# A change to a kernel

A Trainium2 kernel in Tile. Each change is traced through the code before it is run; then its result is given, and at the end why.

## The inputs

From the reference program:

~~~python
kernel_name = 'mk_cond_resid_d4_seqx_r4_21c2b9'
~~~

The reference program's inputs, by name, type and shape:

~~~text
x: float32 [8, 256, 512]
cond_2048: float32 [8, 512]
L0_cond_Wq: float32 [256, 256]
L0_cond_Wo: float32 [256, 256]
L1_cond_W_emb: float32 [512, 1024]
L1_cond_b_emb: float32 [1024]
L1_cond_g_norm: float32 [512]
L1_cond_W_qkv: float32 [512, 1536]
L1_cond_g_q: float32 [32]
L1_cond_g_k: float32 [32]
L1_cond_W_out: float32 [512, 512]
L2_cond_coupling: float32 [512, 512]
L2_cond_bias: float32 [512]
L3_cond_W_ih: float32 [512, 1536]
L3_cond_W_hh: float32 [512, 1536]
L3_cond_b_ih: float32 [1536]
L3_cond_b_hh: float32 [1536]
~~~

## The kernel

This version passes the check below.

~~~python
import math
from contextlib import ExitStack
import concourse.bass as bass
from concourse import mybir
from concourse.masks import make_identity
from concourse._compat import with_exitstack
F32 = mybir.dt.float32
AF = mybir.ActivationFunctionType
ALU = mybir.AluOpType
AX = mybir.AxisListType
PSUM = bass.MemoryType.PSUM
P = 128
B, T, D = 8, 256, 512
NJ = D // P
def attention(ctx, tc, cst, x, cond, wqT, woT, w_emb, b_emb, g_norm, w_qkv, g_q, g_k, w_out, follow):
    nc = tc.nc
    ident = cst["ident"]
    condT = cst["condT"]
    NEG = 1e30
    EPS = 1e-6
    DH = 32
    SC = 1.0 / math.sqrt(DH)
    U = 8
    wp = ctx.enter_context(tc.tile_pool(name="a_w", bufs=1))
    big = ctx.enter_context(tc.tile_pool(name="a_big", bufs=1))
    two = ctx.enter_context(tc.tile_pool(name="a_two", bufs=2))
    sm = ctx.enter_context(tc.tile_pool(name="a_sm", bufs=6))
    first = ExitStack()
    fone = first.enter_context(tc.tile_pool(name="a_fone", bufs=1, side="right"))
    ftwo = first.enter_context(tc.tile_pool(name="a_ftwo", bufs=2, side="right"))
    ps_s = ctx.enter_context(tc.tile_pool(name="a_ps_s", bufs=6, space=PSUM))
    ps_c = ctx.enter_context(tc.tile_pool(name="a_ps_c", bufs=1, space=PSUM))
    def bank(shape, name):
        return ps_s.tile(shape, F32, tag="s", name=name)
    def line(name):
        return sm.tile([P, D], F32, tag="line", name=name, bufs=6)
    dram = ctx.enter_context(tc.tile_pool(name="a_dram", bufs=1, space=bass.MemoryType.DRAM))
    x2d = {}
    xs, mks = {}, {}
    def load(b):
        xs[b] = two.tile([P, 2, D], F32, tag="x", name=f"x_{b}", bufs=5)
        nc.sync.dma_start(xs[b], x[b].rearrange("(k p) t -> p k t", p=P))
        mks[b] = fone.tile([P, D], F32, tag="mk", name=f"mk_{b}", bufs=2)
        nc.sync.dma_start(mks[b], cond[b].partition_broadcast(P))
    wq_sb = fone.tile([P, 2, 256], F32, name="wq_sb")
    with tc.manual_schedule():
        nc.sync.dma_start(wq_sb, wqT.rearrange("(k p) e -> p k e", p=P))
        load(0)
        cst["rest"]()
        vec = wp.tile([12, P], F32, name="vec")
        nc.sync.dma_start(vec[0:8, :], b_emb.rearrange("(f p) -> f p", p=P))
        nc.sync.dma_start(vec[8:12, :], g_norm.rearrange("(f p) -> f p", p=P))
        gq_sb = wp.tile([P, 1], F32, name="gq_sb")
        gk_sb = wp.tile([P, 1], F32, name="gk_sb")
        for i in range(4):
            nc.sync.dma_start(gq_sb[32 * i : 32 * i + 32, :], g_q.unsqueeze(1))
            nc.sync.dma_start(gk_sb[32 * i : 32 * i + 32, :], g_k.unsqueeze(1))
        wemb = [
            two.tile([P, 2 * D], F32, tag=tag, name=f"wemb_{k}", bufs=bufs)
            for k, (tag, bufs) in enumerate((("qT", 1), ("kT", 1), ("vt", 2), ("vt", 2)))
        ]
        for k in range(NJ):
            nc.sync.dma_start(wemb[k], w_emb[k * P : (k + 1) * P, :])
        load(1)
        wo_sb = fone.tile([P, 2, 256], F32, name="wo_sb")
        nc.sync.dma_start(wo_sb, woT.rearrange("(k p) e -> p k e", p=P))
    wqkv_sb = wp.tile([P, NJ, 3 * D], F32, name="wqkv_sb")
    wout_sb = wp.tile([P, NJ, D], F32, name="wout_sb")
    def load_weights():
        nc.sync.dma_start(wqkv_sb, w_qkv.rearrange("(k p) f -> p k f", p=P))
        nc.sync.dma_start(wout_sb, w_out.rearrange("(k p) f -> p k f", p=P))
    gqs = wp.tile([P, 1], F32, name="gqs")
    mhalf = wp.tile([P, 16], F32, name="mhalf")
    nc.vector.memset(mhalf, -0.5)
    ones = wp.tile([P, P], F32, name="ones")
    nc.vector.memset(ones, 1.0)
    negT = wp.tile([P, NJ, B], F32, name="negT")
    nc.vector.tensor_scalar(negT, condT, NEG, -NEG, ALU.mult, ALU.add)
    mxp0 = [fone.tile([P, NJ, P], F32, name=f"mxp0_{i}") for i in range(2)]
    mxp1 = wp.tile([P, 2, P], F32, name="mxp1")
    for t in (*mxp0, mxp1):
        nc.vector.memset(t, 0.0)
    G = wp.tile([P, NJ, B], F32, name="G")
    shift = wp.tile([P, NJ, B], F32, name="shift")
    vecT = wp.tile([P, 12], F32, name="vecT")
    ssT = wp.tile([P, 8, B], F32, name="ssT")
    def modulation():
        nc.vector.tensor_scalar_mul(gqs, gq_sb, SC)
        pv = bank([P, 28], "pvs")
        nc.tensor.transpose(pv, cst["vecs"], ident[0:28, 0:28])
        nc.vector.tensor_copy(cst["vecS"], pv)
        pv = bank([P, 12], "pv")
        nc.tensor.transpose(pv, vec, ident[0:12, 0:12])
        nc.vector.tensor_copy(vecT, pv)
        pe = bank([P, 8, B], "pe")
        for f in range(8):
            for k in range(NJ):
                nc.tensor.matmul(
                    pe[:, f, :],
                    lhsT=wemb[k][:, f * P : (f + 1) * P],
                    rhs=condT[:, k, :],
                    start=(k == 0),
                    stop=(k == NJ - 1),
                )
        nc.vector.tensor_tensor(ssT, pe, vecT[:, 0:8].unsqueeze(2).to_broadcast([P, 8, B]), ALU.add)
        nc.vector.tensor_scalar_add(G, ssT[:, 0:NJ, :], 1.0)
        nc.vector.tensor_tensor(G, G, vecT[:, 8:12].unsqueeze(2).to_broadcast([P, NJ, B]), ALU.mult)
        nc.vector.tensor_copy(shift, ssT[:, NJ:8, :])
    def add_identity():
        for c in range(NJ):
            nc.vector.tensor_add(wout_sb[:, c, c * P : (c + 1) * P], wout_sb[:, c, c * P : (c + 1) * P], ident)
    def values(pc, half, v, exs):
        for k in range(2 * len(exs)):
            for h in range(4):
                nc.tensor.matmul(
                    pc[32 * h : 32 * h + 32, half, :],
                    lhsT=v(k, h) if half == 0 else ones[:, 0:DH],
                    rhs=exs[k // 2][h][:, k % 2, :],
                    start=(k == 0),
                    stop=(k == 2 * len(exs) - 1),
                )
    def weigh(pc, out, n):
        r = sm.tile([P, 256], F32, tag="r", name=f"r_{n}", bufs=2)
        nc.vector.reciprocal(r, pc[:, 1, :])
        nc.vector.tensor_mul(out, pc[:, 0, :], r)
    qms, qtoks, means, scs, bcs, pc0s, ctxTs = {}, {}, {}, {}, {}, {}, {}
    def project(b, e):
        if e == 0:
            qms[b] = ftwo.tile([P, 2, D], F32, tag="qm", name=f"qm_{b}")
            qtoks[b] = ftwo.tile([P, NJ, 256], F32, tag="qtok", name=f"qtok_{b}")
        ps = bank([P, D], f"psq_{b}_{e}")
        for k in range(2):
            nc.tensor.matmul(
                ps, lhsT=wq_sb[:, k, e * P : (e + 1) * P], rhs=xs[b][:, k, :], start=(k == 0), stop=(k == 1)
            )
        nc.vector.tensor_mul(qms[b][:, e, :], ps, mks[b])
        qt = line(f"qt_{b}_{e}")
        means[b, e] = sm.tile([P, 1], F32, tag="mean", name=f"mean_{b}_{e}")
        nc.scalar.activation(qt, ps, AF.Identity, accum_out=means[b, e])
        nc.gpsimd.tensor_scalar_mul(means[b, e], means[b, e], -1.0 / D)
        return qt
    def project_out(b, e, qt):
        pt = bank([P, NJ, P], f"ptq_{b}_{e}")
        for c in range(NJ):
            nc.tensor.transpose(pt[:, c, :], qt[:, c * P : (c + 1) * P], ident)
        nc.scalar.copy(qtoks[b][:, :, e * P : (e + 1) * P], pt)
    def scores0(b, e, kc):
        qm = qms[b]
        ss = [bank([P, D], f"s0_{b}_{e}_{kc}_{h}") for h in range(4)]
        for h in range(4):
            r = 32 * h
            nc.tensor.matmul(
                ss[h], lhsT=qm[r : r + 32, e, kc * P : (kc + 1) * P], rhs=qm[r : r + 32, e, :], start=True, stop=True
            )
        sc = ftwo.tile([P, 4, D], F32, tag="sc", name=f"sc_{b}_{e}_{kc}", bufs=7)
        for h in range(4):
            nc.scalar.copy(sc[:, h, :], ss[h])
        scs[b, e, kc] = sc
    def maxima0(b, e, qc):
        nc.vector.tensor_reduce(
            mxp0[e].rearrange("p q (h i) -> p q h i", i=32)[:, qc, :, 0], scs[b, e, qc], AX.X, ALU.max
        )
    def rows0(b, e):
        pt = bank([P, NJ, P], f"pm0_{b}_{e}")
        for qc in range(NJ):
            nc.tensor.transpose(pt[:, qc, :], mxp0[e][:, qc, :], ident)
        mrow = ftwo.tile([P, D], F32, tag="mrow", name=f"mrow0_{b}_{e}", bufs=1)
        nc.scalar.copy(mrow, pt.rearrange("p q n -> p (q n)"))
        bc = bcs[b, e] = ftwo.tile([P, 4, D], F32, tag="bc", name=f"bc_{b}_{e}", bufs=1)
        row = dram.tile([4, D], F32, tag="row", name=f"row_{b}_{e}", bufs=2)
        nc.sync.dma_start(row, mrow.rearrange("(h i) n -> h i n", i=32)[:, 0, :])
        nc.sync.dma_start(bc, row.rearrange("h n -> (h n)").partition_broadcast(P).rearrange("p (h n) -> p h n", h=4))
    def weights0(b, e, kc):
        sc = scs[b, e, kc]
        nc.vector.tensor_sub(sc, sc, bcs[b, e])
        nc.scalar.activation(sc, sc, AF.Exp, bias=negT[:, kc, b : b + 1], scale=SC)
    def values0(b, e, kc):
        if kc == 0:
            if e == 0:
                ctxTs[b] = fone.tile([P, 2, D], F32, tag="ctxT", name=f"ctxT_{b}")
            pc0s[b, e] = [ps_c.tile([P, D], F32, tag=f"c{i}", name=f"pc0_{b}_{e}_{i}") for i in range(2)]
        sc = scs.pop((b, e, kc))
        for half in range(2):
            for h in range(4):
                o = e * P + h * DH
                nc.tensor.matmul(
                    pc0s[b, e][half][32 * h : 32 * h + 32, :],
                    lhsT=qtoks[b][:, kc, o : o + DH] if half == 0 else ones[:, 0:DH],
                    rhs=sc[:, h, :],
                    start=(kc == 0),
                    stop=(kc == NJ - 1),
                )
    def weigh0(b, e):
        fill = ftwo.tile([P, D], F32, tag="fill", name=f"fill_{b}_{e}", bufs=1)
        nc.gpsimd.tensor_scalar(fill, mks[b], -1.0, means[b, e], ALU.add, ALU.mult)
        cx = ctxTs[b][:, e, :]
        pv, pn = pc0s[b, e]
        for i in range(2):
            t = slice(256 * i, 256 * i + 256)
            r = sm.tile([P, 256], F32, tag="r", name=f"r_0_{b}_{e}_{i}", bufs=2)
            nc.vector.reciprocal(r, pn[:, t])
            nc.vector.scalar_tensor_tensor(cx[:, t], r, 1e30, pv[:, t], ALU.min, ALU.mult)
        nc.gpsimd.tensor_tensor(cx, cx, mks[b], ALU.mult)
        nc.gpsimd.tensor_tensor(cx, cx, fill, ALU.add)
    def masked_out(b):
        for m in range(2):
            ps = bank([P, D], f"pso_{b}_{m}")
            for k in range(2):
                nc.tensor.matmul(
                    ps, lhsT=wo_sb[:, k, m * P : (m + 1) * P], rhs=ctxTs[b][:, k, :], start=(k == 0), stop=(k == 1)
                )
            nc.vector.tensor_add(xs[b][:, m, :], ps, xs[b][:, m, :])
    xhs, xnTs, qTs, kTs, vts, mrows1, exs1, oTs = {}, {}, {}, {}, {}, {}, {}, {}
    def normalize(b):
        ss = sm.tile([P, 2], F32, tag="ss", name=f"ss_{b}")
        xh = [line(f"xh_{b}_{m}") for m in range(2)]
        for m in range(2):
            nc.scalar.activation(xh[m], xs[b][:, m, :], AF.Square, accum_out=ss[:, m : m + 1])
        rr = sm.tile([P, 2], F32, tag="rr", name=f"rr_{b}")
        nc.gpsimd.tensor_scalar(rr, ss, 1.0 / D, EPS, ALU.mult, ALU.add)
        nc.gpsimd.tensor_tensor(rr, rr, mhalf[:, 0:2], ALU.pow)
        for m in range(2):
            nc.scalar.activation(xh[m], xs[b][:, m, :], AF.Copy, scale=rr[:, m : m + 1])
        xhs[b] = xh
    def modulate(b):
        xnT = xnTs[b] = big.tile([P, NJ, 256], F32, tag="xnT", name=f"xnT_{b}")
        xh = xhs[b]
        for c2 in range(2):
            pt = bank([P, 2, 256], f"ptx_{b}_{c2}")
            for i in range(2):
                c = 2 * c2 + i
                for m in range(2):
                    nc.tensor.transpose(pt[:, i, m * P : (m + 1) * P], xh[m][:, c * P : (c + 1) * P], ident)
            for i in range(2):
                c = 2 * c2 + i
                nc.scalar.activation(
                    xnT[:, c, :], pt[:, i, :], AF.Identity, bias=shift[:, c, b : b + 1], scale=G[:, c, b : b + 1]
                )
    def qkv(b, part, m):
        n = f"{b}_{m}_{part}"
        ps = bank([P, D], f"psqkv_{n}")
        for c in range(NJ):
            nc.tensor.matmul(
                ps,
                lhsT=xnTs[b][:, c, m * P : (m + 1) * P],
                rhs=wqkv_sb[:, c, part * D : (part + 1) * D],
                start=(c == 0),
                stop=(c == NJ - 1),
            )
        if part == 2:
            if m == 0:
                vts[b] = two.tile([P, 2, D], F32, tag="vt", name=f"vt_{b}", bufs=2)
            nc.scalar.copy(vts[b][:, m, :], ps)
            return None
        sq = line(f"sq_{n}")
        nc.scalar.activation(sq, ps, AF.Square)
        qr = line(f"qr_{n}")
        nc.scalar.copy(qr, ps)
        return sq, qr
    def qkv_norm(b, part, m, sq, qr):
        n = f"{b}_{m}_{part}"
        s16 = sm.tile([P, 16], F32, tag="s16", name=f"s16_{n}")
        nc.vector.tensor_reduce(s16, sq.rearrange("p (h d) -> p h d", d=DH), AX.X, ALU.add)
        r16 = sm.tile([P, 16], F32, tag="r16", name=f"r16_{n}")
        nc.gpsimd.tensor_scalar(r16, s16, 1.0 / DH, EPS, ALU.mult, ALU.add)
        nc.gpsimd.tensor_tensor(r16, r16, mhalf[:, 0:16], ALU.pow)
        nc.gpsimd.tensor_tensor(
            qr.rearrange("p (h d) -> p h d", d=DH),
            qr.rearrange("p (h d) -> p h d", d=DH),
            r16.unsqueeze(2).to_broadcast([P, 16, DH]),
            ALU.mult,
        )
    def qkv_out(b, part, m, qr):
        pt = bank([P, NJ, P], f"ptqk_{b}_{m}_{part}")
        for c in range(NJ):
            nc.tensor.transpose(pt[:, c, :], qr[:, c * P : (c + 1) * P], ident)
        ts, tag, g = ((qTs, "qT", gqs), (kTs, "kT", gk_sb))[part]
        if m == 0:
            ts[b] = two.tile([P, NJ, 256], F32, tag=tag, name=f"{tag}_{b}", bufs=1)
        nc.scalar.activation(ts[b][:, :, m * P : (m + 1) * P], pt, AF.Copy, scale=g)
    def maxima1(b, c):
        qT, kT = qTs[b], kTs[b]
        ss = [bank([P, 2, 256], f"n1_{b}_{c}_{h}") for h in range(4)]
        for qc in range(2):
            for h in range(4):
                r = 32 * h
                nc.tensor.matmul(
                    ss[h][:, qc, :],
                    lhsT=qT[r : r + 32, c, qc * P : (qc + 1) * P],
                    rhs=kT[r : r + 32, c, :],
                    start=True,
                    stop=True,
                )
        for h in range(4):
            nc.vector.tensor_reduce(mxp1[:, :, 32 * h], ss[h], AX.X, ALU.max)
    def rows1(b, c):
        pt = bank([P, 2, P], f"pm1_{b}_{c}")
        for qc in range(2):
            nc.tensor.transpose(pt[:, qc, :], mxp1[:, qc, :], ident)
        mrows1[b, c] = two.tile([P, 256], F32, tag="mrow1", name=f"mrow1_{b}_{c}")
        nc.scalar.activation(mrows1[b, c], pt.rearrange("p q n -> p (q n)"), AF.Copy, scale=-1.0)
    def weights1(b, c):
        qT, kT, mrow = qTs[b], kTs[b], mrows1[b, c]
        ss = [bank([P, 2, 256], f"s1_{b}_{c}_{h}") for h in range(4)]
        for i in range(2):
            for h in range(4):
                r = 32 * h
                nc.tensor.matmul(
                    ss[h][:, i, :],
                    lhsT=kT[r : r + 32, c, i * P : (i + 1) * P],
                    rhs=qT[r : r + 32, c, :],
                    start=True,
                    stop=False,
                )
            for h in range(4):
                r = 32 * h
                nc.tensor.matmul(
                    ss[h][:, i, :], lhsT=ones[r : r + 1, :], rhs=mrow[r : r + 1, :], start=False, stop=True
                )
        exs1[b, c] = []
        for h in range(4):
            ex = sm.tile([P, 2, 256], F32, tag="ex1", name=f"ex1_{b}_{c}_{h}", bufs=4)
            nc.scalar.activation(ex, ss[h], AF.Exp)
            exs1[b, c].append(ex)
    def values1(b, c):
        if c == 0:
            oTs[b] = big.tile([P, NJ, 256], F32, tag="oT", name=f"oT_{b}")
        pc = bank([P, 2, 256], f"pc1_{b}_{c}")
        for half in range(2):
            values(pc, half, lambda k, h: vts[b][:, k, c * P + h * DH : c * P + (h + 1) * DH], [exs1[b, c]])
        weigh(pc, oTs[b][:, c, :], f"1_{b}_{c}")
    def modulated_out(b, m):
        n = f"{b}_{m}"
        ps = bank([P, D], f"psx2_{n}")
        for c in range(NJ):
            nc.tensor.matmul(
                ps, lhsT=oTs[b][:, c, m * P : (m + 1) * P], rhs=wout_sb[:, c, :], start=(c == 0), stop=(c == NJ - 1)
            )
        x2 = line(f"x2_{n}")
        nc.vector.tensor_tensor(
            x2.rearrange("p (m j i) -> p j m i", j=NJ, m=NJ),
            ps.rearrange("p (j m i) -> p j m i", j=NJ, m=NJ),
            xs[b][:, m, :].rearrange("p (j m i) -> p j m i", j=NJ, m=NJ),
            ALU.add,
        )
        return x2
    def modulated_turn(b, m, x2):
        pt = bank([P, NJ, P], f"ptx2_{b}_{m}")
        for j in range(NJ):
            nc.tensor.transpose(pt[:, j, :], x2[:, j * P : (j + 1) * P], ident)
        if "x2T" in cst:
            nc.scalar.copy(cst["x2T"][:, :, b, m * P : (m + 1) * P], pt)
            return
        o = line(f"x2o_{b}_{m}")
        nc.scalar.copy(o, pt.rearrange("p j n -> p (j n)"))
        x2d[b, m] = dram.tile([P, D], F32, name=f"x2d_{b}_{m}")
        nc.sync.dma_start(x2d[b, m], o)
    PARTS = ((2, 0), (2, 1), (1, 0), (1, 1), (0, 0), (0, 1))
    norms, parts, HEADS, OUT = [], {}, [], []
    for b in range(B):
        per = 2 if b >= B - 2 else 1
        norms.append(U * b + U + (2 if b == B - 1 else 3))
        start = norms[b] + (2 if b != B - 2 else 3)
        for i, part in enumerate(PARTS):
            parts.setdefault(start + i // per, []).append((b, *part))
        HEADS.append(start + len(PARTS) // per)
        OUT.append((HEADS[b] + 6, HEADS[b] + (8 if per == 1 else 7)))
    def at(g, rel, n=1):
        b, r = divmod(g - rel, U)
        return (b, r) if 0 <= b < B and r < n else None
    def heads(g, rel):
        for b in range(B):
            if 0 <= g - HEADS[b] - rel < NJ:
                return b, g - HEADS[b] - rel
        return None
    left = {}
    def leave(kind):
        for key in [k for k in left if k[0] == kind]:
            yield *key[1:], left.pop(key)
    with tc.manual_schedule():
        for g in range(-5, OUT[-1][1] + 2):
            if a := at(g, -4, U):
                scores0(a[0], a[1] // 4, a[1] % 4)
            if a := at(g, 2, U):
                values0(a[0], a[1] // 4, a[1] % 4)
            for a in leave("qt"):
                project_out(*a)
            if g == OUT[-1][1] + 1:
                cst["soon"]()
            for a in leave("x2"):
                modulated_turn(*a)
            if g - 1 in norms:
                modulate(norms.index(g - 1))
            if a := at(g, 1, U):
                weights0(a[0], a[1] // 4, a[1] % 4)
            if (a := at(g, 2, U)) and a[1] % 4 == 3:
                weigh0(a[0], a[1] // 4)
            if a := at(g, -5, 2):
                left["qt", a[0], a[1]] = project(*a)
            if a := at(g, U + 2):
                masked_out(a[0])
            if g == 1:
                modulation()
            if g == U:
                add_identity()
            if g in norms:
                normalize(norms.index(g))
            made = [(part, qkv(*part)) for part in parts.get(g, ())]
            for a in leave("qkv"):
                qkv_out(*a)
            for b in range(B):
                if g in OUT[b]:
                    m = OUT[b].index(g)
                    left["x2", b, m] = modulated_out(b, m)
            for part, lines in made:
                if lines:
                    qkv_norm(*part, *lines)
                    left["qkv", *part] = lines[1]
            if a := heads(g, 1):
                rows1(*a)
            a, a1 = at(g, -4, U), heads(g, 0)
            last = a and a[1] % 4 == 3
            if last:
                maxima0(a[0], a[1] // 4, 3)
            if a1:
                maxima1(*a1)
            if a2 := heads(g, 2):
                values1(*a2)
            if a2 := heads(g, 1):
                weights1(*a2)
            if a and not last:
                maxima0(a[0], a[1] // 4, a[1] % 4)
            if last:
                rows0(a[0], a[1] // 4)
            if (a2 := at(g, -7)) and a2[0] > 1:
                load(a2[0])
            if g == -1:
                load_weights()
            if g == U * B + 2:
                first.close()
                follow()
                for (b, m), d in x2d.items():
                    nc.sync.dma_start(
                        cst["x2T"][:, :, b, m * P : (m + 1) * P], d.rearrange("p (j n) -> p j n", j=NJ)
                    )
def scan_weights(pool, nc, cT, w_ih, w_hh):
    tiles = []
    for name, w in (("cT", cT), ("wih", w_ih), ("whh", w_hh)):
        t = pool.tile([P, NJ, w.shape[1]], F32, name=f"{name}_sb")
        for j in range(NJ):
            nc.sync.dma_start(t[32 * j : 32 * j + 32], w.rearrange("(j m i) n -> j i m n", j=NJ, m=NJ)[j])
        tiles.append(t if w.shape[1] == D else t.rearrange("p m (g n) -> p m g n", n=D))
    return tiles
def scans(ctx, tc, cst, bias, b_ih, b_hh, x2T, out):
    nc = tc.nc
    condS = cst["condS"]
    DT, EPSL, ALPHA, BETA, CLAMP = 0.01, 0.08, 0.7, 0.8, 20.0
    A1, A2, A6 = 0.5 * DT, DT, DT / 6.0
    OFF = ALPHA / BETA
    aE = A1 * EPSL
    LM = aE * BETA
    IC = (A1, A1, A2, A6)
    LIN = (1.0 + A1, A1, A2, 1.0 / 3.0 + A6)
    CUB = tuple(c / 3.0 for c in IC)
    WP = (
        -A1,
        -A1 + A1 * LM,
        -A2 + A2 * LM * (1.0 - LM),
        -A6 + A6 * 2.0 * LM * (1.0 - LM + LM * LM),
    )
    EQ = (
        (),
        (1.0 - A1 * aE,),
        (1.0 + A2 * LM * aE, -A2 * aE),
        (
            -1.0 / 3.0 - A6 * 2.0 * LM * LM * aE,
            1.0 / 3.0 + A6 * 2.0 * LM * aE,
            2.0 / 3.0 - A6 * 2.0 * aE,
        ),
    )
    PP = 1.0 - A6 * EPSL * BETA * (
        1.0 + 2.0 * (1.0 - LM) + 2.0 * (1.0 - LM + LM * LM) + 1.0 - 2.0 * LM * (1.0 - LM + LM * LM)
    )
    PQ = (
        A6 * EPSL * (1.0 - BETA * (2.0 * aE - 2.0 * LM * aE + 2.0 * LM * LM * aE)),
        A6 * EPSL * (2.0 - BETA * (2.0 * aE - 2.0 * LM * aE)),
        A6 * EPSL * (2.0 - BETA * 2.0 * aE),
        A6 * EPSL,
    )
    wp = ctx.enter_context(tc.tile_pool(name="s_w", bufs=1))
    st = ctx.enter_context(tc.tile_pool(name="s_st", bufs=3))
    tmp = ctx.enter_context(tc.tile_pool(name="s_tmp", bufs=3))
    chp = ctx.enter_context(tc.tile_pool(name="s_ch", bufs=4))
    two = ctx.enter_context(tc.tile_pool(name="s_two", bufs=2))
    psp = ctx.enter_context(tc.tile_pool(name="s_ps", bufs=1, space=PSUM))
    def rows(j):
        return slice(32 * j, 32 * j + 32)
    cT_sb, wih_sb, whh_sb = cst["weights"]
    vecT = cst["vecS"]
    US = (A1, A1, A2, A6)
    stt = nc.vector.scalar_tensor_tensor
    TS = 4
    LAG = 2 * TS - 1
    US_CH = 16
    HM = NJ // 2
    us, x3T = {}, {}
    def tanh_half(src, half, n):
        tT = tmp.tile([P, HM, B], F32, tag=f"tT{half}", name=f"tT{half}_{n}")
        nc.scalar.activation(tT, src[:, half * HM : (half + 1) * HM, :], AF.Tanh)
        return tT
    q, tT = condS, cst["tanh"]
    ic_ps = [psp.tile([P, P], F32, name=f"ic{i}") for i in range(2)]
    for t in ic_ps:
        nc.vector.memset(t, 0.0)
    ubias = wp.tile([P, 4, NJ], F32, name="ubias")
    for s in range(4):
        nc.vector.tensor_scalar(ubias[:, s, :], vecT[:, 0:NJ], US[s], -US[s] * OFF, ALU.mult, ALU.add)
    p = st.tile([P, NJ, B], F32, tag="p", name="p_init")
    nc.vector.tensor_scalar_add(p, condS, -OFF)
    W = tmp.tile([P, 5, NJ, B], F32, tag="W", name="W_init")
    for s in range(4):
        stt(W[:, s], p, WP[s], ubias[:, s, :].unsqueeze(2).to_broadcast([P, NJ, B]), ALU.mult, ALU.add)
    nc.vector.tensor_scalar_mul(W[:, 4], p, PP)
    for s in range(4):
        stt(W[:, s], x2T[:, :, :, 0], US[s], W[:, s], ALU.mult, ALU.add)
    pg_ps = psp.tile([P, P], F32, name="pg")
    gi_ps = psp.tile([P, 3, P], F32, name="gi")
    idle_ps = psp.tile([P, P], F32, name="idle")
    hqs = psp.tile([P, 2, NJ, B], F32, name="hqs")
    sqmm = psp.tile([P, 2, 2, NJ, B], F32, name="sqmm")
    own = psp.tile([P, 8, NJ, B], F32, name="own")
    tr, nn1, tn, hm = (own[:, i] for i in range(4))
    pgt = own[:, 4:8].rearrange("p m a b -> p m (a b)")
    hzs = [wp.tile([P, NJ, 120], F32, name=f"hz{i}") for i in range(3)]
    gbias = wp.tile([P, 12, 32], F32, name="gbias")
    gis = [wp.tile([P, 16, 32], F32, name=f"gis{i}") for i in range(3)]
    def gru_init(part):
        if part < 3:
            nc.gpsimd.memset(hzs[part], 0.0)
        if part == 3:
            nc.gpsimd.tensor_copy(state3(hzs[0]), condS.unsqueeze(2).to_broadcast([P, NJ, 3, B]))
        if part in (4, 5, 6):
            nc.gpsimd.tensor_copy(
                gis[part - 4][:, 8:12, :], vecT[:, NJ + 20 : NJ + 24].unsqueeze(2).to_broadcast([P, 4, 32])
            )
        if part in (7, 8, 9):
            g = 4 * (part - 7)
            nc.gpsimd.tensor_copy(
                gbias[:, g : g + 4, :], vecT[:, NJ + g : NJ + g + 4].unsqueeze(2).to_broadcast([P, 4, 32])
            )
        if part in (7, 8):
            nc.gpsimd.tensor_tensor(
                gbias[:, g : g + 4, :],
                gbias[:, g : g + 4, :],
                vecT[:, NJ + 12 + g : NJ + 16 + g].unsqueeze(2).to_broadcast([P, 4, 32]),
                ALU.add,
            )
    def state3(hz):
        return hz.rearrange("p k (g x) -> p k g x", x=40)[:, :, :, 0:B]
    def drive(c, s, m):
        if (s, m) == (0, 0):
            us[c] = two.tile([P, US_CH, 4, NJ, B], F32, tag="us", name=f"us_{c}")
        nc.scalar.activation(
            us[c][:, :, s, m, :].rearrange("p t b -> p b t"),
            x2T[:, m, :, c * US_CH : (c + 1) * US_CH],
            AF.Identity,
            bias=ubias[:, s, m : m + 1],
            scale=US[s],
        )
    def scaled(x, coefs):
        c = tmp.tile([P, 4, NJ, B], F32, tag="cx", name="cx", bufs=4)[:, 0 : len(coefs)]
        for i, f in enumerate(coefs):
            nc.scalar.activation(c[:, i], x, AF.Copy, scale=f)
        return c
    def linear_p(t, pt):
        x = tmp.tile([P, 5, NJ, B], F32, tag="W", name=f"W_{t}")
        c = scaled(pt, WP)
        nc.gpsimd.tensor_tensor(x[:, 0:4], c, us[t // US_CH][:, t % US_CH], ALU.add)
        nc.scalar.activation(x[:, 4], pt, AF.Copy, scale=PP)
        return x
    def take(i, x):
        c = scaled(x, [EQ[s][i] for s in range(i + 1, 4)] + [PQ[i]])
        nc.gpsimd.tensor_tensor(W[:, i + 1 : 5], W[:, i + 1 : 5], c, ALU.add)
    def coupling(tT, ps):
        for k in range(NJ):
            for j in range(NJ):
                nc.tensor.matmul(
                    ps[32 * j : 32 * j + B, :],
                    lhsT=tT[k // HM][:, k % HM, :],
                    rhs=cT_sb[:, k, j * P : (j + 1) * P],
                    start=(k == 0),
                    stop=(k == NJ - 1),
                )
    INPUTS = (((0, 0, 3), (1, 0, 1)), ((1, 1, 3), (2, 0, 2)), ((2, 2, 3), (3, 0, 3)), ())
    def input_gates(c, part):
        for k, g0, g1 in INPUTS[part]:
            for j in range(NJ):
                nc.tensor.matmul(
                    gi_ps[rows(j), g0:g1, :],
                    lhsT=x3T[c][:, k, :],
                    rhs=wih_sb[:, k, g0:g1, j * P : (j + 1) * P],
                    start=(k == 0),
                    stop=(k == NJ - 1),
                )
    def input_gate_out(c, g):
        x = tmp.tile([P, NJ, 32], F32, tag="git", name=f"git_{c}_{g}", bufs=2)
        nc.vector.transpose(x.rearrange("p m n -> p (m n)"), gi_ps[:, g, :])
        d = 4 * g if g < 2 else 12
        nc.gpsimd.tensor_tensor(gis[c % 3][:, d : d + 4, :], x, gbias[:, 4 * g : 4 * g + 4, :], ALU.add)
    FILL = ((), ((0, 0, 2),), ((0, 2, 3), (1, 0, 3), (2, 0, 1)), ((2, 1, 3), (3, 0, 3)))
    def gru_products(tau, s):
        for k, g0, g1 in FILL[s]:
            for g in range(g0, g1):
                for j in range(NJ):
                    nc.tensor.matmul(
                        pg_ps[rows(j), :],
                        lhsT=hzs[tau % 3][:, k, 32 * g : 32 * g + 32],
                        rhs=whh_sb[:, k, g, j * P : (j + 1) * P],
                        start=((k, g) == (0, 0)),
                        stop=((k, g) == (NJ - 1, 2)),
                    )
    gru = {}
    def of_step(tau):
        return slice(B * (tau % TS), B * (tau % TS) + B)
    def gru_1(tau):
        nc.vector.transpose(pgt.rearrange("p m n -> p (m n)"), pg_ps)
        v = tmp.tile([P, 12, B], F32, tag="v", name=f"v_{tau}", bufs=2)
        nc.vector.tensor_add(
            v.rearrange("p (g m) b -> p g m b", m=NJ),
            pgt.rearrange("p m (g b) -> p g m b", b=B)[:, 0:3],
            gis[tau // TS % 3].rearrange("p (g m) n -> p g m n", m=NJ)[:, 0:3, :, of_step(tau)],
        )
        nc.scalar.activation(tr, v[:, 0:4, :], AF.Tanh, scale=0.5)
        tz = tmp.tile([P, NJ, B], F32, tag="tz", name=f"tz_{tau}", bufs=2)
        nc.scalar.activation(tz, v[:, 4:8, :], AF.Tanh, scale=0.5)
        z = tmp.tile([P, NJ, B], F32, tag="z", name=f"z_{tau}", bufs=2)
        nc.gpsimd.tensor_scalar(z, tz, 0.5, 0.5, ALU.mult, ALU.add)
        zh = tmp.tile([P, NJ, B], F32, tag="zh", name=f"zh_{tau}", bufs=2)
        nc.gpsimd.tensor_tensor(zh, z, hzs[tau % 3][:, :, 0:B], ALU.mult)
        z1 = tmp.tile([P, NJ, B], F32, tag="z1", name=f"z1_{tau}", bufs=2)
        nc.gpsimd.tensor_scalar(z1, tz, -0.5, 0.5, ALU.mult, ALU.add)
        gru.update(v=v, zh=zh, z1=z1)
    def gru_2(tau):
        stt(nn1, tr, 1.0, gru["v"][:, 8:12, :], ALU.add, ALU.mult)
        nn = tmp.tile([P, NJ, B], F32, tag="nn", name=f"nn_{tau}", bufs=2)
        stt(nn, nn1, 0.5, gis[tau // TS % 3][:, 12:16, of_step(tau)], ALU.mult, ALU.add)
        nc.scalar.activation(tn, nn, AF.Tanh)
    def gru_3():
        nc.vector.tensor_mul(hm, tn, gru["z1"])
    def gru_4(tau):
        hz = hzs[(tau + 1) % 3]
        nc.vector.tensor_tensor(
            state3(hz),
            hm.unsqueeze(2).to_broadcast([P, NJ, 3, B]),
            gru["zh"].unsqueeze(2).to_broadcast([P, NJ, 3, B]),
            ALU.add,
        )
        x = x3T[tau // TS][:, :, of_step(tau)]
        nc.gpsimd.tensor_tensor(x, x, hz[:, :, 0:B], ALU.add)
    def write_out(c):
        o = two.tile([P, NJ, 32], F32, tag="o", name=f"o_{c}")
        nc.vector.transpose(o.rearrange("p m n -> p (m n)"), x3T[c].rearrange("p m n -> p (m n)"))
        for j in range(NJ):
            nc.sync.dma_start(
                out[:, c * TS : (c + 1) * TS, j * P : (j + 1) * P].rearrange("b t n -> t b n"),
                o[rows(j)].rearrange("p m n -> p (m n)"),
            )
    def keep_warm(rounds):
        for k in range(rounds):
            for j in range(NJ):
                nc.tensor.matmul(
                    idle_ps[32 * j : 32 * j + B, :],
                    lhsT=condS[:, k, :],
                    rhs=cT_sb[:, k, j * P : (j + 1) * P],
                    start=True,
                    stop=True,
                )
    with tc.manual_schedule():
        made = []
        for t in range(T + LAG + 1):
            osc = t < T
            tau = t - LAG
            prod, cell = 0 <= tau < T, 1 <= tau <= T
            inp = TS <= t < T + TS
            c, part = t // TS - 1, t % TS
            if osc:
                if t % TS == 0:
                    x3T[t // TS] = chp.tile([P, NJ, 32], F32, tag="x3T", name=f"x3T_{t // TS}")
                qs = q
            for s in range(4):
                n = f"{t}_{s}"
                ic = ic_ps[s % 2]
                if osc:
                    coupling(tT, ic)
                if inp and s == 0:
                    input_gates(c, part)
                if t < T + LAG and (not prod or s == 0) and not (inp and s == 0 and INPUTS[part]):
                    keep_warm(2)
                if not osc and t < T + LAG and s == 3:
                    keep_warm(2)
                if osc:
                    sq, mm, hq = sqmm[:, 0, s % 2], sqmm[:, 1, s % 2], hqs[:, s % 2]
                    nc.scalar.activation(sq, qs, AF.Square, scale=math.sqrt(CUB[s]))
                if cell and s == 0:
                    gru_1(tau - 1)
                if cell and s == 1:
                    gru_2(tau - 1)
                if osc:
                    if s == 3:
                        stt(W[:, 4], qs, PQ[3], W[:, 4], ALU.mult, ALU.add)
                        p = st.tile([P, NJ, B], F32, tag="p", name=f"p_{t}")
                        nc.vector.tensor_scalar(p, W[:, 4], CLAMP - OFF, -CLAMP - OFF, ALU.min, ALU.max)
                    stt(mm, sq, LIN[s], qs, ALU.subtract, ALU.mult)
                if cell and s == 1:
                    gru_3()
                if osc:
                    nc.vector.tensor_sub(hq, W[:, s], mm)
                if cell and s == 1:
                    gru_4(tau - 1)
                if prod:
                    gru_products(tau, s)
                if osc:
                    if s < 3:
                        take(s, qs)
                    if s == 2 and t // US_CH + 1 < T // US_CH:
                        drive(t // US_CH + 1, t % US_CH // NJ, t % NJ)
                    if t == 0 and s < 3:
                        for i in range(*((0, 5), (5, 10), (10, 16))[s]):
                            drive(0, i // NJ, i % NJ)
                    if 0 < t < TS and s > 0:
                        gru_init(3 * t - 3 + s - 1)
                    if t == TS and s == 1:
                        gru_init(9)
                    if s == 3 and t + 1 < T:
                        W_next = linear_p(t + 1, p)
                if s == 3:
                    now, made = made, []
                    if cell and (tau - 1) % TS == TS - 1:
                        made.append((tau - 1) // TS)
                    if not osc:
                        now, made = now + made, []
                    for x in now:
                        write_out(x)
                if inp and (part, s) in ((2, 2), (2, 3), (3, 2)):
                    input_gate_out(c, {(2, 2): 0, (2, 3): 1, (3, 2): 2}[part, s])
                if osc:
                    qn = tmp.tile([P, NJ, B], F32, tag="qn", name=f"qn_{n}", bufs=4)
                    tTn = []
                    for half in range(2):
                        m2 = slice(half * HM, (half + 1) * HM)
                        icT = tmp.tile([P, HM, 32], F32, tag=f"icT{half}", name=f"icT{half}_{n}", bufs=2)
                        nc.vector.transpose(icT.rearrange("p m n -> p (m n)"), ic[:, half * 64 : half * 64 + 64])
                        stt(qn[:, m2, :], icT[:, :, 0:B], IC[s], hq[:, m2, :], ALU.mult, ALU.add)
                        if s < 3 or t + 1 < T:
                            tTn.append(tanh_half(qn, half, n))
                    tT = tTn
                    qs = qn
            if osc:
                q = st.tile([P, NJ, B], F32, tag="q", name=f"q_{t}")
                nc.gpsimd.tensor_scalar(q, qs, CLAMP, -CLAMP, ALU.min, ALU.max)
                if t + 1 < T:
                    W = W_next
                x = x3T[t // TS][:, :, of_step(t)]
                nc.gpsimd.tensor_tensor(x, x2T[:, :, :, t], q, ALU.add)
@with_exitstack
def tile_kernel(
    ctx: ExitStack, tc, x, cond, wqT, woT, w_emb, b_emb, g_norm, w_qkv, g_q, g_k, w_out, cT, bias, w_ih, w_hh, b_ih, b_hh, out
):
    nc = tc.nc
    cp = ctx.enter_context(tc.tile_pool(name="const", bufs=1))
    ident = cp.tile([P, P], F32, name="ident")
    make_identity(nc, ident)
    condT = cp.tile([P, NJ, B], F32, name="condT")
    condS = cp.tile([P, NJ, B], F32, name="condS")
    vecS = cp.tile([P, 28], F32, name="vecS")
    with tc.tile_pool(name="first", bufs=1) as fp, tc.tile_pool(name="first_ps", bufs=1, space=PSUM) as fps:
        cond_sb = fp.tile([B, D], F32, name="cond_sb")
        nc.sync.dma_start(cond_sb, cond)
        pc = fps.tile([P, NJ, B], F32, name="pc")
        for j in range(NJ):
            nc.tensor.transpose(pc[:, j, :], cond_sb[:, j * P : (j + 1) * P], ident[0:B, 0:B])
        nc.vector.tensor_copy(condT, pc)
        cond_p = fp.tile([B, D], F32, name="cond_p")
        nc.vector.tensor_copy(
            cond_p.rearrange("b (m j i) -> b j m i", j=NJ, m=NJ), cond_sb.rearrange("b (j m i) -> b j m i", j=NJ, m=NJ)
        )
        pc2 = fps.tile([P, NJ, B], F32, name="pc2")
        for m in range(NJ):
            nc.tensor.transpose(pc2[:, m, :], cond_p[:, m * P : (m + 1) * P], ident[0:B, 0:B])
        nc.vector.tensor_copy(condS, pc2)
    vec = cp.tile([28, P], F32, name="vecs")
    def rest():
        for r, v in ((0, bias), (4, b_ih), (16, b_hh)):
            for g in range(v.shape[0] // D):
                nc.sync.dma_start(
                    vec[r + 4 * g : r + 4 * g + 4, :].rearrange("m (j i) -> m j i", j=NJ),
                    v[g * D : (g + 1) * D].rearrange("(j m i) -> m j i", j=NJ, m=NJ),
                )
    tanh = cp.tile([P, 2, NJ // 2, B], F32, name="tanh0")
    def soon():
        nc.scalar.activation(tanh, condS.rearrange("p (s m) b -> p s m b", s=2), AF.Tanh)
        cst["tanh"] = [tanh[:, half] for half in range(2)]
    cst = {"soon": soon, "ident": ident, "condT": condT, "condS": condS, "vecS": vecS, "vecs": vec, "rest": rest}
    with ExitStack() as a:
        def follow():
            pool = ctx.enter_context(tc.tile_pool(name="s_weights", bufs=1, side="right", reuse_waits="tile"))
            cst["weights"] = scan_weights(pool, nc, cT, w_ih, w_hh)
            cst["x2T"] = pool.tile([P, NJ, B, T], F32, name="x2T")
        attention(a, tc, cst, x, cond, wqT, woT, w_emb, b_emb, g_norm, w_qkv, g_q, g_k, w_out, follow)
    with ExitStack() as s:
        scans(s, tc, cst, bias, b_ih, b_hh, cst["x2T"], out)
_INS = [
    ("x", False),
    ("cond_2048", False),
    ("L0_cond_Wq", True),
    ("L0_cond_Wo", True),
    ("L1_cond_W_emb", False),
    ("L1_cond_b_emb", False),
    ("L1_cond_g_norm", False),
    ("L1_cond_W_qkv", False),
    ("L1_cond_g_q", False),
    ("L1_cond_g_k", False),
    ("L1_cond_W_out", False),
    ("L2_cond_coupling", True),
    ("L2_cond_bias", False),
    ("L3_cond_W_ih", False),
    ("L3_cond_W_hh", False),
    ("L3_cond_b_ih", False),
    ("L3_cond_b_hh", False),
]
def kernel(**inputs):
    import numpy as np
    import concourse.bacc as bacc
    import concourse.tile as tile
    from concourse.bass_utils import run_bass_kernel_spmd
    nc = bacc.Bacc("TRN2", target_bir_lowering=False, num_devices=1)
    arrays, args = {}, []
    for name, transposed in _INS:
        a = np.asarray(inputs[name])
        a = np.ascontiguousarray(a.T if transposed else a)
        arrays[f"in_{name}"] = a
        args.append(nc.dram_tensor(f"in_{name}", a.shape, mybir.dt.from_np(a.dtype), kind="ExternalInput").ap())
    args.append(nc.dram_tensor("out_0", (B, T, D), F32, kind="ExternalOutput").ap())
    with tile.TileContext(nc) as tc:
        tile_kernel(tc, *args)
    r = run_bass_kernel_spmd(nc, [arrays], core_ids=[0])
    return r.results[0]["out_0"]
~~~

## The check

Each version is built for the chip and then run in the instruction-level simulator with its race detector on. The run must end, and the outputs must be finite and agree with the reference within bounds. A version can fail by a data race, a semaphore race, a deadlock, NaN or inf, wrong values, a read of memory that it has not written, or a refusal by the build. The simulator fills memory that was never written with NaN and refuses most reads of bytes that still belong to an earlier tile. Tile gives a tile its slot at its first write; tiles of one tag take their slots in the order in which the code first writes them, while other ready work may be reordered; a deadlock over slots is found when the kernel is built. The race detector takes semaphore waits and drains, with what follows from them, as order. Queue order serves between TensorE's matmuls and transposes, except in the row-tile case below; on another engine it does not order a compute instruction's write after an earlier compute instruction's read, whatever the distance. It also counts as data races, when nothing orders them, two engines on one PSUM bank and 32-partition quadrant, reads included; two matmuls from different row tiles of one tiling mode into one bank and quadrant; and two Pool instructions in which different Q7 cores both read or both write the same 16 partitions, the cores being counted from each operand's start partition. A wait on an engine's compute instruction covers its earlier compute instructions. Most reads of SBUF or PSUM bytes last written under another tensor's name are refused, padding included.

## Change 1, to the kernel above

~~~diff
--- before.py
+++ after.py
@@ -356,12 +356,13 @@
         x2d[b, m] = dram.tile([P, D], F32, name=f"x2d_{b}_{m}")
         nc.sync.dma_start(x2d[b, m], o)
     PARTS = ((2, 0), (2, 1), (1, 0), (1, 1), (0, 0), (0, 1))
+    PAIRS = ((1, 0), (2, 0), (1, 1), (0, 0), (0, 1), (2, 1))
     norms, parts, HEADS, OUT = [], {}, [], []
     for b in range(B):
         per = 2 if b >= B - 2 else 1
         norms.append(U * b + U + (2 if b == B - 1 else 3))
         start = norms[b] + (2 if b != B - 2 else 3)
-        for i, part in enumerate(PARTS):
+        for i, part in enumerate(PARTS if per == 1 else PAIRS):
             parts.setdefault(start + i // per, []).append((b, *part))
         HEADS.append(start + len(PARTS) // per)
         OUT.append((HEADS[b] + 6, HEADS[b] + (8 if per == 1 else 7)))
~~~

### Trace

1. One hunk.
   - It adds the tuple `PAIRS`.
   - For batches with `per == 2` (b = 6 and 7) it changes the order in which `qkv(b, part, m)` is issued.
   - Affected: first-write times for tags `vt` (2 slots), `qT` and `kT` (1 slot each), the use of `line` (6 slots), and the order of the s-banks. No shape or new operand is introduced.

2. Timetable.
   - b=5: `norms` = 51, start 53, per 1, HEADS 59, OUT (65, 67).
   - b=6: `norms` = 59, start 59+3 = 62, per 2, parts at 62, 63, 64, HEADS 65, OUT (71, 72).
   - b=7: `norms` = 66, start 68, parts at 68, 69, 70, HEADS 71.
   - Old pairs for b=6: V,V at 62; K,K at 63; Q,Q at 64.
   - New pairs: K0,V0 at 62; K1,Q0 at 63; Q1,V1 at 64.

3. Does each `m == 0` allocation still come before its `m == 1` use? In `PAIRS`, (1,0) precedes (1,1), (2,0) precedes (2,1), and (0,0) precedes (0,1). `vts[b]`, `qTs[b]` and `kTs[b]` therefore exist when the second half is written.

4. Is everything complete before the heads start? Q1 of b=6 is projected at 64 and turned by `qkv_out` at g=65. That call comes earlier in the trip than `maxima1(6,0)`. V1 is written at 64, and `values1(6,0)` first reads it at 67. The data are complete in time.

5. `vt` has 2 slots. vt_6 is first written at 62, while vt_5 is read until `values1(5,3)` at 64; vt_4 was last read by `values1(4,3)` at 51+2+3 = 56. vt_7 at 68 takes vt_5's slot, free after 64. This tag closes.

6. `line` has 6 slots.
   - Trip 62 takes two lines (sq, qr for K0) and trip 63 takes four.
   - The sq of 62 is consumed in 62 by `qkv_norm`; the qr of 62 is read by `qkv_out` at 63, after the four new ones are written.
   - That makes six tiles in six slots, and trip 64 reuses those of 62. No x2 or xh line falls in 62 to 64, since `OUT[4]` is (57, 59) and xh_6 is read by `modulate` at 60. It fits.

7. `qT` has 1 slot: `bufs=1` in `ts[b] = two.tile([P, NJ, 256], F32, tag=tag, name=f"{tag}_{b}", bufs=1)`. qT_6 is first written by `qkv_out(6,0,0)` at 64. The last reader of qT_5 is `weights1(5,3)`, at HEADS+1+3 = 63. The write comes after the last read.

8. `kT` has 1 slot. K0 of b=6 is now projected at 62, so `left["qkv", *part] = lines[1]` is taken at g=63, and `qkv_out(6,1,0)` first writes kT_6 there. Before the change this fell at 64. kT_5 is still read by `lhsT=kT[r : r + 32, c, i * P : (i + 1) * P]` in `weights1(5,3)`, called under `heads(g, 1)` at g = 59+1+3 = 63. Which comes first within trip 63? `for a in leave("qkv"): qkv_out(*a)` stands well above both `rows1(*a)` and `weights1(*a2)`. The new write is therefore issued before the old tile's last reads.

9. Can the write simply be delayed until those reads finish?
   - It is a ScalarE `nc.scalar.activation(ts[b][:, :, m * P : (m + 1) * P], pt, AF.Copy, scale=g)`.
   - `weights1(5,3)` needs `mrows1[5,3]`, written by another ScalarE activation in `rows1(5,3)`, later in the same trip.
   - The Trainium skill's PSUM page states that the ScalarE queue is strict FIFO. The block is under `tc.manual_schedule()`, so the written order is taken as the order of that queue.
   - The kT_6 copy waits for the release of kT_5; that release waits for the matmuls of `weights1(5,3)`; those wait for mrow1; mrow1 is queued behind the kT_6 copy. This is a cycle.

10. Is the same met elsewhere? For b=7, K0 at 68 is turned at 69, and `weights1(6,3)` is at 65+4 = 69: the same cycle again. For per 1, b=5's kT write is at 56, while `weights1(4,3)` is at 51+4 = 55, so the unchanged order keeps the write after the read.

11. Weighing: `vt`, `qT`, `line` and completeness all hold. The early kT_6 write into a single slot whose tenant has later readers is fixed by the issue order, on every run. The only escape would be the builder moving that copy past `rows1` and `weights1`, which the manual schedule argues against. The forecast is a slot deadlock, reported while the kernel is built.

Verdict before the run: it deadlocks (chance of passing: 5 in 100).

### Result

The version deadlocked.

~~~text
DeadlockException: Deadlock detected!
Tile kT_6_4999 (needed by I-5000, InstActivation from kernel.py::280) is waiting for a slot of tag 'kT' of pool 'a_two' (bufs=1); all of that tag's slots are held by kT_5_4459.
If the tiles on a line above must be live at the same time, raise bufs= for their tag or give some of them another tag.
  line 845, in kernel: with tile.TileContext(nc) as tc:
~~~

## Trying a fix

Steps 8 and 9 found it: `kT_6_4999`, wanted by activation I-5000, is the `qkv_out(6,1,0)` copy of trip 63. The sole slot (`bufs=1`) is `kT_5_4459`'s until `weights1(5,3)`. Only that turn, and step 10's trip-69 twin, must follow `weights1`.

~~~diff
--- before.py
+++ after.py
@@ -408,6 +408,8 @@
                 normalize(norms.index(g))
             made = [(part, qkv(*part)) for part in parts.get(g, ())]
-            for a in leave("qkv"):
-                qkv_out(*a)
+            turns = list(leave("qkv"))
+            if not heads(g, 1):
+                for turn in turns:
+                    qkv_out(*turn)
             for b in range(B):
                 if g in OUT[b]:
@@ -430,4 +432,6 @@
             if a2 := heads(g, 1):
                 weights1(*a2)
+                for turn in turns:
+                    qkv_out(*turn)
             if a and not last:
                 maxima0(a[0], a[1] // 4, a[1] % 4)
~~~

Only the turns of trips 63 and 69 move; `heads(g, 1)` is empty wherever another turn falls. The kT copy then follows `rows1` and the last readers. The K0 `qr` line lives to the end of its trip, still within six `line` slots, and trips 64 and 70 find it freed. `qT` is first written one trip later. No SBUF is added. The residual risk is an unforeseen cycle over banks. Chance of passing: 91 in 100.

The patched version passed the check.

The run confirms that, with the turns of trips 63 and 69 deferred, the slot is free in time; the patched version was not run on a chip. For the check the patch cures the fault and keeps `PAIRS`. "Only that turn" is too narrow: the Q0 turns must follow `weights1` too, and already do at 64 and 70. Given up is the two turns' early place; putting both V parts first is another mend.

## Why change 1 failed

The deciding rule is one slot under a written order: a new tile's first write must not stand before the old tile's last reads where these depend on work queued behind that write. The slot count is in the code; the strict FIFO of ScalarE is on the Trainium skill's PSUM page. Under `PARTS`, K0 and K1 of b=6 fell at 63 and were turned at 64, one trip after those reads.

On a chip. The build stops while the instructions are being ordered, so no program exists and nothing reaches a chip.

The trace in hindsight. Step 8 decided the case by placing write and reads in one trip, with the write first. Step 9's cycle holds, but it leaves out a link: the matmuls that read `kT_5` do not read mrow1 themselves. Those of `i` = 1 stand in the TensorE queue behind the `i` = 0 matmuls that do. The message settles step 11's doubt: the builder did not move the copy past `rows1` and `weights1`. Step 9's reading of `tc.manual_schedule()` as queue order was an inference, and it fits the message. Step 10's second cycle recounts correctly but was never reported, since the build stopped at b=6; the patched version defers that turn too, so its need there was not tested alone.

To carry over. When a change reorders the parts of a hand-scheduled pipeline, recompute for each tag the trip of the new tile's first write and of the last use of the tile whose slot it takes. If both fall in one trip, check which call is written first there. Where the write stands before the use, in that trip or an earlier one, check whether the use depends on work queued behind the write.
